# A change to a kernel

A Trainium2 kernel in raw Bass. Each change is traced through the code before it is run; then its result is given, and at the end why.

## The inputs

From the reference program:

~~~python
kernel_name = 'mk_adaln_attn_ffn_d1_seqx_r8_0cfcb1'
~~~

The reference program's inputs, by name, type and shape:

~~~text
x: float32 [8, 128, 128]
cond_1024: float32 [8, 128]
L0_cond_Wx: float32 [128, 128]
L0_cond_Wh: float32 [128, 128]
L0_cond_b: float32 [128]
L0_attn_latent_w: float32 [128, 36]
L0_attn_latent_b: float32 [36]
L0_attn_Wd_w: float32 [16, 128, 36]
L0_attn_Wd_b: float32 [16, 36]
L0_attn_out_w: float32 [576, 128]
L0_attn_out_b: float32 [128]
L0_cond2_conv_b: float32 [128]
L0_cond2_Wp: float32 [128, 128]
L0_cond2_bp: float32 [128]
L0_cond2_Ws: float32 [128, 64]
L0_cond2_bs: float32 [64]
L0_cond2_A_log: float32 [64]
L0_cond2_dt_log: float32 [64]
L0_cond2_Wo: float32 [64, 128]
L0_cond2_bo: float32 [128]
L0_ffn_Wqkv: float32 [6, 128, 3072]
L0_ffn_q_scale: float32 [6, 64]
L0_ffn_k_scale: float32 [6, 64]
L0_ffn_Wo: float32 [6, 1024, 128]
L0_ffn_ln_g: float32 [6, 128]
L0_ffn_ln_b: float32 [6, 128]
L0_ffn_W1: float32 [6, 128, 682]
L0_ffn_b1: float32 [6, 682]
L0_ffn_W2: float32 [6, 341, 128]
L0_ffn_b2: float32 [6, 128]
~~~

## The kernel

This version passes the check below. Parts that the changes do not touch are left out, as marked.

~~~python
from contextlib import ExitStack
import concourse.bass as bass
import numpy as np
from concourse import mybir
ALU = mybir.AluOpType
ACT = mybir.ActivationFunctionType
AX_X = mybir.AxisListType.X
F32 = mybir.dt.float32
BF16 = mybir.dt.bfloat16
F32R = mybir.dt.float32r
I32 = mybir.dt.int32
P = 128
NB = 8
T = 128
D = 128
MASKED = -1e30
AH, AL = 16, 36
ODD = 64
SN = 64
HT_AT = 3
DEPTH, FH, FD, WIN = 6, 16, 64, 32
INNER = FH * FD
# ... lines 23 to 27 left out
BANK = 512
TANH_CLAMP = 7.99881172180175781
SMALL_SQ = float(np.float32(0.0004) * np.float32(0.0004))
TANH_N = (-2.76076847742355e-16, 2.00018790482477e-13, -8.60467152213735e-11, 5.12229709037114e-08,
          1.48572235717979e-05, 6.37261928875436e-04, 4.89352455891786e-03)
TANH_Q = (1.19825839466702e-06, 1.18534705686654e-04, 2.26843463243900e-03, 4.89352518554385e-03)
# ... lines 34 to 42 stand in the diff
RING = 4
def constants():
    half = np.arange(0, FD, 2, dtype=np.float32)
# ... lines 46 to 50 left out
    scale = (base[None, :] ** power[:, None]).astype(np.float32)
    cos, sin = np.cos(freqs), np.sin(freqs)
    rot = [np.concatenate(a, 1) for a in (
        (SCORE_SCALE * cos * scale, SCORE_SCALE * cos * scale), (SCORE_SCALE * sin * scale, -SCORE_SCALE * sin * scale),
        (cos / scale, cos / scale), (sin / scale, -sin / scale))]
# ... lines 56 to 72 left out
def program(nc, A, out):
    ctx = ExitStack()
    with ctx:
        def sb(name, shape, dt=F32):
            return ctx.enter_context(nc.sbuf_tensor(name, shape, dt))
        def sem(name):
            return ctx.enter_context(nc.semaphore(name))
        bank = ctx.enter_context(nc.psum_tensor("bank", [P, 8, BANK], F32))
        eye = sb("eye", [P, P])
# ... lines 82 to 89 left out
        wh = sb("wh", [D, D])
        rnn_b = sb("rnn_b", [D, 1])
# ... lines 92 to 108 left out
        qkv_w = sb("qkv_w", [D, 2, 3 * INNER])
# ... lines 110 to 121 left out
        X = sb("X", [P, NB, D])
# ... lines 123 to 125 left out
        prob = sb("prob", [P, FH * T])
# ... lines 127 to 145 left out
        small = sb("small", [SN, 8])
# ... lines 147 to 173 left out
        def own(which, *shape):
            size, at = int(np.prod(shape)), own_at[which]
            own_at[which] = at + size
            flat = bank[:, OWN_BANKS[which], at:at + size]
            if len(shape) == 1:
                return flat
            names = "abc"[:len(shape)]
            return flat.rearrange("p (%s) -> p %s" % (" ".join(names), " ".join(names)),
# ... lines 182 to 188 stand in the diff
        f_guess = own(0, NB, 3, 4)
        c_upper = sb("c_upper", [P, NB, 3, 3])
# ... lines 191 to 202 left out
        h_now = sb("h_now", [P, NB])
# ... lines 204 to 209 left out
        tri = [tile[:] for tile in (qT, kT)]
        guess_x = b1[:].rearrange("p a n -> p (a n)")[:, 0:NB * (D + 1)].rearrange("p (n k) -> p n k", k=D + 1)
# ... lines 212 to 220 stand in the diff
        in_att = sem("in_att")
        in_gate = sem("in_gate")
# ... lines 223 to 234 left out
        w_split = sem("w_split")
        rnn_op = sem("rnn_op")
# ... lines 237 to 243 stand in the diff
        diag_x_ready = [sem("diag_x%d" % half) for half in range(2)]
        zeros_ready = sem("zeros_ready")
# ... lines 246 to 250 left out
        x_scanned = sem("x_scanned")
        less_guess = sem("less_guess_x")
# ... lines 253 to 255 left out
        sum_ready = [sem("sum_h"), sem("sum_x")]
        h_made = sem("h_made")
        h_static = sem("h_static")
        own_const = sem("own_const")
# ... lines 260 to 267 stand in the diff
        a_kvT = sem("a_kvT")
        a_kn = sem("a_kn")
# ... lines 270 to 352 left out
        def value(eng, x):
            return x if isinstance(x, int) else eng.snap(x)
# ... lines 355 to 364 left out
        def _(sp):
# ... lines 366 to 370 left out
            sp.dma_start(wh[:], A["L0_cond_Wh"]).then_inc(in_rnn, 16)
            sp.dma_start(rnn_b[:], column("L0_cond_b")).then_inc(in_rnn, 16)
# ... lines 373 to 399 left out
            for src, dst in (("L0_ffn_ln_g", ln_g), ("L0_ffn_ln_b", ln_b)):
                sp.dma_start(dst[:], A[src].rearrange("l c -> c l"), allow_slow_non_contiguous=True).then_inc(in_gate, 16)
            def load_layer(layer, half):
# ... lines 403 to 412 left out
                ):
                    sp.dma_start(dst, src).then_inc(in_w, 16)
            def send_diagonals_x(step, slot):
                for d in range(2):
                    src = x_part[d][:, step, :] if isinstance(step, int) else x_part[d][:, bass.ds(step, 1), :].rearrange(
                        "p a n -> p (a n)")
                    dst = bass.AP(ring.tensor, (slot * P * 2 + d) * NB * D, [[2 * NB * D + 1, P], [D, NB], [1, 1]])
                    sp.dma_start(dst, src.unsqueeze(2), allow_slow_non_contiguous=True).then_inc(diag_x_sent, 16)
            def bring_diagonals_x(slot, half):
                rows = slice(4 * half, 4 * half + 4)
                sp.dma_start(diag[1][:, :, rows, :].bitcast(F32), ring[slot][:, :, rows, :]).then_inc(diag_x_ready[half], 16)
# ... lines 424 to 428 left out
            sp.wait_ge(x_split, 1)
# ... lines 430 to 441 left out
            sp.wait_ge(rest_ready[1], 1)
            bring_diagonals_x(1, 0)
            with sp.Fori(0, T // RING) as turn:
                for u in range(RING):
                    t = RING * turn + u
                    sp.wait_ge(rest_ready[1], value(sp, 2 * t + 2))
                    bring_diagonals_x((u + 1) % RING, 1)
                    sp.wait_ge(rest_ready[1], value(sp, 2 * t + 3))
                    bring_diagonals_x((u + 2) % RING, 0)
# ... lines 451 to 458 stand in the diff
            for layer in range(2, DEPTH):
                sp.wait_ge(in_w, LAYER_LOADS * layer)
# ... lines 461 to 466 left out
        def _(pool):
            for tile in (f_add[:], rest_seq, fix_add):
                pool.memset(tile, 0.0)
            pool.memset(xT[:, T:T + 2, :], 0.0)
# ... lines 471 to 477 stand in the diff
            for block_, series in enumerate(BLOCKS):
                if block_ != 1:
# ... lines 480 to 486 left out
            pool.memset(guess_x[:, :, 0:1], OFFSET).then_inc(rnn_const, 1)
# ... lines 488 to 504 left out
            for layer in range(DEPTH):
                for n in range(2):
                    pool.tensor_tensor(rope_l[:, layer, 2 * n:2 * n + 2, :], rope[:, 2 * n:2 * n + 2, :],
                                       qk_scale[:, n, layer, :].unsqueeze(1).to_broadcast([P, 2, FD]), ALU.mult)
            pool.wait_ge(cond_ready, 1)
            for k in range(NB):
                pool.tensor_scalar(conv_w[:, k, :], wp[:], condT[:, k:k + 1], None, ALU.mult)
            def triangle(n, src, half, done):
                rows = slice(4 * half, 4 * half + 4)
                pool.tensor_tensor(tri[n][:, rows, :], upto[:].unsqueeze(1).to_broadcast([P, 4, D]),
                                   src[:, rows].unsqueeze(2).to_broadcast([P, 4, D]), ALU.mult).then_inc(done, 1)
            def place_sums_x(half, count):
# ... lines 517 to 534 stand in the diff
            pool.tensor_scalar(minus_eye, eye[:], -1.0, None, ALU.mult).then_inc(rnn_const, 1)
            pool.wait_ge(xT_sb, 2)
            for half in range(2):
# ... lines 538 to 542 left out
            with pool.Fori(0, T) as t:
                this, two = value(pool, t + 1), value(pool, 2 * t)
                counts = [value(pool, two + n) for n in (1, 2, 3, 4)]
                pool.wait_ge(h_static, this)
                triangle(0, h_now[:], 1, tri_h_second)
                pool.wait_ge(split_h, this)
                diagonal(0, 0, 0, part[:, 0, 0:4], diag_upper_h)
# ... lines 550 to 556 stand in the diff
                    triangle(1, later, half, tri_x)
                pool.wait_ge(x_scanned, this)
                place_sums_x(0, counts[2])
                place_sums_x(1, counts[3])
            pool.wait_ge(h_static, T + 1)
            pool.tensor_copy(hT[:, :, T + HT_AT], h_now[:]).then_inc(h_ready, 1)
            pool.wait_ge(in_att, IN_ATT)
            pool.wait_ge(xT_pe, 2)
            pool.tensor_tensor(x_tok[:], x_tok[:], outb[:].unsqueeze(1).to_broadcast([P, NB, D]),
                               ALU.add).then_inc(pool_up, 1)
# ... lines 567 to 571 left out
            def slot(i, par, new, score, mid, old, ahead):
                def link(ins, semaphore, count):
                    ins.then_inc(semaphore, 1)
                    pool.wait_ge(semaphore, count)
                i = value(pool, i)
                def rotated(c):
# ... lines 578 to 582 left out
                    pool.tensor_tensor(o, c_, s_[:, :, ::-1, :], ALU.add).then_inc(rot_sum, 1)
# ... lines 584 to 591 left out
                def scaled(c):
                    pool.wait_ge(rot_sum, four + (c + 1))
                    pool.tensor_tensor(heads_of(qk[:, c, :], 8), heads_of(qk[:, c, :], 8),
                                       rs[:, c, :].unsqueeze(2).to_broadcast([P, 8, FD]),
                                       ALU.mult).then_inc(qk_ready, 1)
# ... lines 597 to 600 left out
                def add_bias():
                    half = place(pool, i - 2)[2]
                    pool.tensor_tensor(xmb[:, par, :], xm[:, par, :], one(b2, half), ALU.add).then_inc(xmb_ready, 1)
# ... lines 604 to 625 left out
        def _(act):
            act.wait_ge(xT_pe, 2)
            act.copy(xT[:, 0:T, 4:8].rearrange("c t b -> c b t"), heads_of(bank[:, 1, :], 4, T)).then_inc(xT_sb, 1)
            act.wait_ge(bp_pe, 1)
            act.activation(bpc[:], bank[:, 3, 0:1], ACT.Identity, bias=bp[:], scale=1.0).then_inc(bpc_ready, 1)
            def lower_h():
                for n in range(4, 8):
                    ins = act.activation(diag[0][:, 1, n, :], eye[:], ACT.Copy, scale=part[:, 1, n:n + 1])
                ins.then_inc(diag_lower_h[1], 1)
            def triangle_mid():
                for n in (2, 3):
                    ins = act.activation(tri[0][:, n, :], upto[:], ACT.Copy, scale=h_now[:, n:n + 1])
                ins.then_inc(tri_h_mid, 1)
            def take_sums_x(half, count):
                sums_ = bank[:, SUM_BANKS_X[half], :]
                act.wait_ge(sum_ready[1], count)
                act.activation(guess_x[:, 4 * half:4 * half + 4, 1:], sums_.rearrange("p (n k) -> p n k", k=D),
# ... lines 643 to 670 stand in the diff
            act.wait_ge(banks_begun, 1)
            for half in range(2):
# ... lines 673 to 675 left out
            with act.Fori(0, T) as t:
                this, two = value(act, t + 1), value(act, 2 * t)
# ... lines 678 to 694 stand in the diff
                place_rests_x(0, counts[2])
                place_rests_x(1, counts[3])
            def latent(i, par, new, mid, old, ahead):
# ... lines 698 to 700 left out
                def exp(n, sub):
                    act.wait_ge(a_sub, sub)
                    act.activation(prob[:, 1024 * n:1024 * n + 1024], prob[:, 1024 * n:1024 * n + 1024], ACT.Exp,
                                   scale=float(D // AH) ** -0.5).then_inc(a_exp, 1)
                def probs(c):
                    act.wait_ge(a_pT, four + (c - 3))
                    act.copy(probT[:, 4 * c:4 * c + 4, :], heads_of(bank[:, 4 + c % 2, :], 4, T)).then_inc(a_pTe, 1)
                if new:
                    act.wait_ge(a_kv, i + 1)
                    act.activation(kvT[:, par, :], bank[0:ODD + AL, 7, 0:T], ACT.Identity, bias=latb[:],
                                   scale=1.0).then_inc(a_kvT, 1)
                if mid:
                    exp(1, two)
                if new:
                    act.wait_ge(a_kn, i + 1)
                    act.copy(kv[:, par, 0:AL], bank[:, 7, T:T + AL]).then_inc(a_kna, 1)
# ... lines 717 to 719 left out
                if old:
                    act.wait_ge(a_x1T, i - 1)
                    act.copy(x1T[:, par, NB - 1:], bank[:, 1, 0:T]).then_inc(a_x1Te, 1)
# ... lines 723 to 726 left out
                    act.activation(one(gate_c, b), bank[SN:2 * SN, 0, 0:T], ACT.Tanh, bias=bpc[SN:2 * SN, :],
                                   scale=1.0).then_inc(g_pre, 1)
# ... lines 729 to 733 left out
                if mid:
                    for c in (0, 1):
                        act.wait_ge(a_pv, two + (c - 1))
                        act.copy(attT[:, 4 * c:4 * c + 4, :], heads_of(bank[:, 6 + c, :], 4, T)).then_inc(a_zTe, 1)
# ... lines 738 to 743 left out
            act.activation(gate_e[:], gate_e[:], ACT.Exp, scale=-1.0).then_inc(g_a, 1)
            act.wait_ge(g_a, 2)
            act.activation(gate_e[:], gate_e[:], ACT.Ln, bias=1.0).then_inc(g_a, 1)
            def bring(unit, par):
                act.wait_ge(x_ready, unit + 1)
                act.copy(xs[:, par, :], one(X, place(act, unit)[0])).then_inc(xs_ready, 1)
            def shifted(unit, par):
                act.wait_ge(xT_ready, unit + 1)
                act.copy(xsT[0:64, par, :], bank[0:64, 4, 0:T])
                act.copy(xsT[64:128, par, 1:T], bank[64:128, 4, 0:T - 1]).then_inc(xsT_ready, 1)
            def slot(i, par, new, score, mid, old, ahead):
# ... lines 755 to 762 left out
                def values(c):
# ... lines 764 to 766 left out
                    act.copy(v_tok[:, par, 8 * c:8 * c + 8, :], heads_of(bank[:, c, :], 8)).then_inc(v_ready, 1)
                def probs(c):
                    act.wait_ge(pT_ready[c % 2], two + (c // 2 - 3))
                    act.copy(probT[:, 4 * c:4 * c + 4, :], heads_of(bank[:, 4 + c % 2, :], 4, T)).then_inc(
                        pT_copied[c % 2], 1)
                def turned(c):
                    act.wait_ge(qkT_ready[c % 2], two + (c // 2 - 1))
                    dst = (qT, kT)[c % 2]
                    h = 4 * (c // 2)
                    act.copy(dst[:, h:h + 4, :], heads_of(bank[:, 4 + c % 2, :], 4, T)).then_inc(qkT_copied[c % 2], 1)
# ... lines 777 to 790 left out
                def normed():
                    layer = place(act, i - 3)[1]
                    act.wait_ge(xnT_ready, i - 2)
                    act.activation(xnT[:], bank[:, 6, 0:T], ACT.Identity, scale=ln_g[:, bass.ds(layer, 1)],
                                   bias=ln_b[:, bass.ds(layer, 1)]).then_inc(xnT_copied, 1)
# ... lines 796 to 801 left out
                def hidden():
                    act.wait_ge(hgT_ready, i - 2)
                    act.copy(hgT[:, 0:2, :], heads_of(bank[:, 7, 0:2 * T], 2, T))
                    act.copy(hgT[0:FI - 256, 2, :], bank[0:FI - 256, 7, 2 * T:3 * T]).then_inc(hgT_copied, 1)
# ... lines 806 to 852 left out
            act.copy(warm[:], eye[:, 0:2]).then_inc(warm_ready, 1)
# ... lines 854 to 856 left out
        def _(dve):
# ... lines 858 to 875 left out
            count = [0]
            def step(ins):
                count[0] += 1
                ins.then_inc(rnn_op, 1)
                return count[0]
            def after(n):
                dve.wait_ge(rnn_op, n)
            def upper(dst, src):
                return step(dve.tensor_scalar(dst.bitcast(I32), src.bitcast(I32), UPPER, None, ALU.bitwise_and))
            def tt(dst, a, b, op):
                return step(dve.tensor_tensor(dst, a, b, op))
            def open_step(this):
                dve.wait_ge(h_made, this)
                dve.tensor_copy(h_now[:], h_own).then_inc(h_static, 1)
                dve.tensor_tensor(tri[0][:, 0:2, :], upto[:].unsqueeze(1).to_broadcast([P, 2, D]),
                                  h_own[:, 0:2].unsqueeze(2).to_broadcast([P, 2, D]), ALU.mult).then_inc(tri_h_first, 1)
                n_u = upper(part[:, 0, :], h_own)
# ... lines 893 to 910 stand in the diff
            def tanh():
                xc, big, q0_big, xt = (q_tmp[:, n, :] for n in range(4))
                cells = [P, NB, 3, 3]
                n_x = step(dve.tensor_scalar(clamped, pre, TANH_CLAMP, -TANH_CLAMP, ALU.min, ALU.max))
                n_x = step(dve.tensor_scalar(xc, pre, TANH_CLAMP, -TANH_CLAMP, ALU.min, ALU.max))
                after(n_x)
                one_, other = (a.unsqueeze(2).unsqueeze(3).to_broadcast(cells) for a in (clamped, xc))
                n_z = tt(f_keep[:, :, :, 1:4], one_, other, ALU.mult)
                n_w = tt(fix_keep[:, :, :, 1:10:3], one_, other, ALU.mult)
                after(n_z)
                z = f_keep[:, :, 0, 1]
                n_f = step(dve.tensor_tensor_scan(
                    f_guess.rearrange("p n a k -> p (n a k)"), f_keep.rearrange("p n a k -> p (n a k)"),
                    f_add[:].rearrange("p n a k -> p (n a k)"), 0.0, ALU.mult, ALU.add))
# ... lines 925 to 934 left out
                halves = f_part[:].rearrange("p (n a k) c -> p n a k c", a=3, k=3)
                n_h = upper(halves[:, :, :, :, 0], low)
# ... lines 937 to 955 left out
                n_h = upper(quot_part[:, :, 0], nq)
# ... lines 957 to 972 left out
                tt(q_seq[:, :, 0], clamped, fix_trace[:, :, 1, 8], ALU.mult)
                after(tt(q_seq[:, :, 5], nq, fix_trace[:, :, 2, 9], ALU.mult))
                dve.tensor_tensor_scan(
                    q_trace.rearrange("p n k -> p (n k)"), q_keep.rearrange("p n k -> p (n k)"),
                    q_seq[:].rearrange("p n k -> p (n k)"), 0.0, ALU.mult, ALU.add).then_inc(h_made, 1)
# ... lines 978 to 980 left out
            for n, w in enumerate((wh, wx)):
                w_upper = w_tmp[:, n, :]
                after(upper(w_upper, w[:]))
                dve.tensor_copy(w_part[:, n, 0], w_upper)
                dve.tensor_tensor(w_part[:, n, 1], w[:], w_upper, ALU.subtract).then_inc(w_split, 1)
# ... lines 986 to 992 stand in the diff
                dve.sem_clear(rnn_op)
                for u in range(UNROLL):
# ... lines 995 to 1017 stand in the diff
                scores = bank[:, 2:4, :].rearrange("p a (h t) -> p (a h) t", t=T)
                dve.wait_ge(ready, count + 1)
                dve.tensor_reduce(mx[:, n, :], scores, AX_X, ALU.max).then_inc(done_max, 1)
                dve.wait_ge(done_max, count + 1)
                dve.tensor_tensor(prob[:, 1024 * n:1024 * n + 1024].rearrange("p (h t) -> p h t", t=T), scores,
                                  mx[:, n, :].unsqueeze(2).to_broadcast([P, 8, T]), ALU.subtract).then_inc(done_sub, 1)
            def latent(i, par, new, mid, old, ahead):
                i = value(dve, i)
                two = value(dve, 2 * i)
                def normalise_latent(n):
                    rows = prob[:, 1024 * n:1024 * n + 1024].rearrange("p (h t) -> p h t", t=T)
                    count = two + (n - 1)
                    dve.wait_ge(a_exp, count)
                    dve.tensor_reduce(den[:, n, :], rows, AX_X, ALU.add).then_inc(a_den, 1)
                    dve.wait_ge(a_den, count)
                    dve.reciprocal(rden[:, 8 * n:8 * n + 8], den[:, n, :]).then_inc(a_rd, 1)
                    dve.wait_ge(a_rd, count)
                    dve.tensor_tensor(rows, rows, rden[:, 8 * n:8 * n + 8].unsqueeze(2).to_broadcast([P, 8, T]),
                                      ALU.mult).then_inc(a_norm, 1)
                if mid:
                    normalise_latent(0)
                if new:
                    for c in (0, 1):
                        dve.wait_ge(a_q, 2 * i + (c + 1))
                        dve.tensor_tensor(qT[0:ODD + AL, 4 * c:4 * c + 4, :], heads_of(bank[0:ODD + AL, c, :], 4, T),
                                          wdb[:, 4 * c:4 * c + 4].unsqueeze(2).to_broadcast([ODD + AL, 4, T]),
                                          ALU.add).then_inc(a_qT, 1)
# ... lines 1045 to 1049 left out
                if mid:
# ... lines 1051 to 1054 left out
                    dve.tensor_tensor(x1s[:, 1 - par, :], bank[:, 6, 0:D], one(x_tok, j), ALU.add).then_inc(a_x1, 1)
# ... lines 1056 to 1077 left out
            dve.tensor_copy(small[:, 2:3], small[:, 1:2]).then_inc(g_y, 1)
            for c in (0, 1):
                dve.wait_ge(g_out, c + 1)
                dve.tensor_tensor(X[:, 4 * c:4 * c + 4, :], heads_of(bank[:, c, :], 4, D),
                                  bo2[:].unsqueeze(1).to_broadcast([P, 4, D]), ALU.add).then_inc(x_ready, NB // 2)
            def slot(i, par, new, score, mid, old, ahead):
# ... lines 1084 to 1087 left out
                def rotate(c):
# ... lines 1089 to 1092 left out
                    for n, dst in ((0, rot_c), (1, rot_s)):
                        table = rope_l[:, bass.ds(layer, 1), 2 * (c % 2) + n, :]
                        ins = dve.tensor_tensor(heads_of(dst[:, c % 2, :], 8), head, table.to_broadcast([P, 8, FD]),
                                                ALU.mult)
                    ins.then_inc(rot_ready, 1)
                def squares(c):
                    dve.tensor_reduce(ss[:, c, :], heads_of(sq[:, c % 2, :], 8), AX_X, ALU.add).then_inc(ss_ready, 1)
# ... lines 1100 to 1105 left out
                def subtract():
# ... lines 1107 to 1118 left out
                def normalise(n):
                    dve.wait_ge(s_rden[n], i)
                    dve.tensor_tensor(rows_of(n), rows_of(n),
                                      rden[:, 8 * n:8 * n + 8].unsqueeze(2).to_broadcast([P, 8, T]),
                                      ALU.mult).then_inc(p_ready, 1)
                two = value(dve, 2 * i)
                if old:
                    batch_k, _, half_k = place(dve, i - 3)
                    bias = one(b1, half_k)
                    count = value(dve, 2 * i - 5)
                if mid:
                    mine = xm[:, par, :]
                def gate_bias():
                    dve.wait_ge(hg_ready, count)
                    dve.tensor_tensor(gate_in[:], bank[:, 7, 0:FI], bias[:, FI:2 * FI], ALU.add).then_inc(gate_ready, 1)
                def value_bias():
                    dve.wait_ge(hg_ready, count + 1)
                    dve.tensor_tensor(bank[:, 6, 0:FI], bank[:, 6, 0:FI], bias[:, 0:FI], ALU.add).then_inc(val_ready, 1)
                def gated():
                    dve.wait_ge(val_ready, i - 2)
                    dve.wait_ge(gelu_ready, i - 2)
                    dve.tensor_tensor(hg[:], bank[:, 6, 0:FI], gate_g[:], ALU.mult).then_inc(mul_ready, 1)
                def add_attended():
                    dve.wait_ge(o_ready, i - 1)
                    dve.tensor_tensor(mine, bank[:, 6, 0:D], one(X, place(dve, i - 2)[0]), ALU.add).then_inc(xm_ready, 1)
# ... lines 1144 to 1151 left out
                def add_hidden():
                    dve.wait_ge(y_ready, i - 2)
                    dve.wait_ge(xmb_ready, i - 2)
                    dve.tensor_tensor(one(X, batch_k), bank[:, 7, 0:D], xmb[:, 1 - par, :], ALU.add).then_inc(x_ready, 1)
                def norm():
                    dve.wait_ge(rstd_ready, i - 1)
                    dve.tensor_scalar(xn[:, 0:64], mine[:, 0:64], mv[:, 0:1], rstd[:, 1:2], ALU.subtract, ALU.mult)
                    dve.tensor_scalar(xn[:, 64:128], bank[:, 6, 0:64], mv[:, 0:1], rstd[:, 1:2], ALU.subtract,
                                      ALU.mult).then_inc(xn_ready, 1)
# ... lines 1161 to 1198 left out
                if score:
                    normalise(1)
# ... lines 1201 to 1212 stand in the diff
            pe.wait_ge(in_x, 64)
            for half in range(2):
                for b in range(4):
                    ins = pe.transpose(bank[:, half, b * T:(b + 1) * T], x_tok[:, 4 * half + b, :], eye[:])
                ins.then_inc(xT_pe, 1)
            pe.transpose(bank[:, 2, 0:NB], cond[:], eye[0:NB, 0:NB]).then_inc(cond_pe, 1)
            pe.wait_ge(in_const, IN_CONST)
            pe.matmul(bank[:, 3, 0:1], wp[:], conv_b[:], start=True, stop=True).then_inc(bp_pe, 1)
            def times(dst, n, w, d, a, b):
                return pe.matmul(dst, w_part[:, n, w], diag[n][:, d, a:b, :].rearrange("p n k -> p (n k)"),
                                 start=False, stop=True, skip_group_check=True)
            def sums_x(half, count):
                pe.wait_ge(tri_x, count)
# ... lines 1226 to 1236 stand in the diff
                a, b = 4 * half, 4 * half + 4
                at = bank[:, REST_BANKS_X[half], :]
                rows = at.rearrange("p (n k) -> p n k", k=D)
                pe.wait_ge(guessed, count)
                pe.wait_ge(less_guess, count)
                pe.matmul(rows, eye[:], guess_x[:, a:b, 0:D], start=False, stop=True, skip_group_check=True)
# ... lines 1243 to 1246 left out
                ins.then_inc(rest_ready[1], 1)
# ... lines 1248 to 1252 left out
            for bnk in REST_BANKS_X:
                ins = pe.matmul(bank[:, bnk, :], eye[:], x_tok[:, 0:4, :].rearrange("p n k -> p (n k)"), start=True, stop=True)
# ... lines 1255 to 1259 left out
            offset_h()
            with pe.Fori(0, T) as t:
# ... lines 1262 to 1293 stand in the diff
                    ins = pe.transpose(dst[:, m * T:(m + 1) * T], src[:, cols + m * P:cols + (m + 1) * P], eye[:])
                ins.then_inc(done, 1)
            def prob_block(h):
                return 1024 * (h // 8) + 512 * (h % 2) + P * (h % 8 // 2)
            def probs_transposed(c, done):
                for m in range(4):
                    at = prob_block(4 * c + m)
                    ins = pe.transpose(bank[:, 4 + c % 2, m * T:(m + 1) * T], prob[:, at:at + P], eye[:])
                ins.then_inc(done, 1)
            def mask(which):
                for bnk in (2, 3):
                    pe.matmul(bank[:, bnk, :], eye16[:], masks[:, which, :], start=True, stop=True)
            def scores(n, q, k, width, done):
                for m in range(4):
                    for odd in (0, 1):
                        rows = slice(64 * odd, 64 * odd + width)
                        ins = pe.matmul(bank[:, 2 + odd, m * T:(m + 1) * T], q[rows, 4 * n + m, :], k(rows, 4 * n + m),
                                        start=False, stop=True, skip_group_check=True)
                ins.then_inc(done, 1)
            def latent(i, par, new, mid, old, ahead):
# ... lines 1314 to 1330 left out
                if new:
# ... lines 1332 to 1345 left out
                    pe.transpose(bank[:, 7, T:T + ODD + AL], kvT[:, par, :], eye[0:ODD + AL, 0:ODD + AL]).then_inc(
# ... lines 1347 to 1352 left out
                if old:
# ... lines 1354 to 1356 left out
                    pe.transpose(bank[:, 1, 0:T], x1s[:, par, :], eye[:]).then_inc(a_x1T, 1)
# ... lines 1358 to 1387 left out
            pe.wait_ge(pool_up, 3)
            pe.wait_ge(h_ready, T + 1)
# ... lines 1390 to 1396 stand in the diff
            for half in range(2):
                for b in range(4):
# ... lines 1399 to 1401 left out
            def turn(unit, par):
                pe.wait_ge(xs_ready, unit + 1)
                pe.transpose(bank[:, 4, 0:T], xs[:, par, :], eye[:]).then_inc(xT_ready, 1)
            def slot(i, par, new, score, mid, old, ahead):
# ... lines 1406 to 1445 left out
                def all_scores(n):
                    for which in range(2):
                        pe.wait_ge(qkT_copied[which], two + (n - 1))
# ... lines 1449 to 1475 left out
                def turn_normed():
                    pe.wait_ge(xn_ready, i - 2)
                    pe.transpose(bank[:, 6, 0:T], xn[:], eye[:]).then_inc(xnT_ready, 1)
# ... lines 1479 to 1577 left out
~~~

## The check

Each version is built for the chip and then run in the instruction-level simulator with its race detector on. The run must end, and the outputs must be finite and agree with the reference within bounds. A version can fail by a data race, a semaphore race, a deadlock, NaN or inf, wrong values, a read of memory that it has not written, or a refusal by the build. The simulator fills memory that was never written with NaN and refuses most reads of bytes that still belong to an earlier tile.

## Change 1, to the kernel above

~~~diff
--- before.py
+++ after.py
@@ -34,9 +34,10 @@
 BLOCKS = (TANH_N[0:4], TANH_N[3:7], TANH_Q)
 CLEAR = ((0, 0, 0), (0, 2, 5), (0, 3, 8))
 UPPER = -4096
-REST_BANKS_H, REST_BANKS_X = (2, 3), (4, 6)
+REST_BANKS_H, GUESS_BANKS_H, MINUS_BANKS_H = (0, 3), (1, 4), (2, 5)
 SUM_BANKS_X = REST_BANKS_H
-OWN_BANKS = (5, 7)
+REST_BANKS_X = MINUS_BANKS_H
+OWN_BANKS = (6, 7)
 Q_TERMS = 7
 OFFSET = 12.0
 UNROLL = 4
@@ -182,7 +183,7 @@
                                   **dict(zip(names[1:], shape[1:])))
         pre = own(0, NB)
         offset = sb("offset", [P, 2])
-        offset16 = sb("offset16", [1, D + BANK], BF16)
+        offset16 = sb("offset16", [1, 2 * D + BANK], BF16)
         signs = sb("signs", [P, 2])
         f_keep = own(0, NB, 3, 4)
         f_add = sb("f_add", [P, NB, 3, 4])
@@ -212,9 +213,14 @@
         x_part = [tile[:].rearrange("p b c -> p (b c)").rearrange("p (t n) -> p t n", n=NB) for tile in (X, X1)]
         w_tmp = qk[:, 0:2, 0:D]
         minus_eye = qk[:, 2, 0:P]
-        adds = [qkv_w[:, n, :].rearrange("p (n i c) -> p n i c", n=NB, c=3) for n in range(2)]
-        bias_at = [tile[:, :, D - 1, 2] for tile in adds]
-        chain = [qkv_w[:, n, :].rearrange("p (n i) -> p n i", n=NB) for n in range(2)]
+        adds = qkv_w[:, 1, :].rearrange("p (n i c) -> p n i c", n=NB, c=3)
+        bias_at = adds[:, :, D - 1, 2]
+        chain = qkv_w[:, 1, :].rearrange("p (n i) -> p n i", n=NB)
+        guess_h = qkv_w[:, 0, 0:NB * D].rearrange("p (n k) -> p n k", n=NB)
+        def bank_rows(which):
+            return bank[:, which, :].rearrange("p (n k) -> p n k", k=D)
+        minus_h = [bank_rows(which) for which in MINUS_BANKS_H]
+        links_h = [bank[:, first:first + 3, :].rearrange("p c (n k) -> p n k c", k=D) for first in REST_BANKS_H]
         ring = nc.dram_tensor('diag_ring', (RING, P, 2, NB, D), F32, kind='Internal').ap()
         in_x = sem("in_x")
         in_rnn = sem("in_rnn")
@@ -237,7 +243,7 @@
         h_ready = sem("h_ready")
         split_h = sem("split_h")
         x_split = sem("x_split")
-        guess_placed = sem("guess_placed_h")
+        guess_copied = sem("guess_copied_h")
         minus_placed = [sem("minus_placed_h%d" % half) for half in range(2)]
         diag_upper_h = sem("diag_upper_h")
         diag_lower_h = [sem("diag_lower_h%d" % half) for half in range(2)]
@@ -260,8 +266,10 @@
         guessed = sem("guessed_x")
         diff_ready = sem("diff_h")
         rest_ready = [sem("rest_h"), sem("rest_x")]
-        rest_placed = [sem("rest_placed_h"), sem("rest_placed_x")]
-        sum_placed = [sem("sum_placed_h"), sem("sum_placed_x")]
+        rest_placed_x = sem("rest_placed_x")
+        sum_placed_x = sem("sum_placed_x")
+        x_folded = sem("x_folded")
+        h_folded = sem("h_folded")
         a_q = sem("a_q")
         a_qT = sem("a_qT")
         a_kv = sem("a_kv")
@@ -451,8 +459,8 @@
                     sp.wait_ge(diag_x_sent, value(sp, 32 * t + 32 * RING))
                     send_diagonals_x(value(sp, (t + RING) % T), u)
             sp.wait_ge(h_ready, T + 1)
-            sp.wait_ge(rest_placed[1], 2 * T + 2)
-            sp.wait_ge(sum_placed[1], 2 * T + 2)
+            sp.wait_ge(rest_placed_x, 2 * T + 2)
+            sp.wait_ge(sum_placed_x, 2 * T + 2)
             load_layer(0, 0)
             sp.wait_ge(in_w, LAYER_LOADS)
             load_layer(1, 1)
@@ -471,7 +479,8 @@
             pool.memset(offset[:, 0:1], -OFFSET)
             pool.memset(offset[:, 1:2], OFFSET)
             pool.memset(offset16[:, 0:D], 1.0)
-            pool.memset(offset16[:, D:], OFFSET)
+            pool.memset(offset16[:, D:2 * D], -1.0)
+            pool.memset(offset16[:, 2 * D:], OFFSET)
             pool.memset(signs[:, 0:1], 1.0)
             pool.memset(signs[:, 1:2], -1.0).then_inc(rnn_const, 1)
             pool.wait_ge(rnn_const, 1)
@@ -517,18 +526,14 @@
                 rows = slice(4 * half, 4 * half + 4)
                 src = guess_x[:, rows, 1:]
                 pool.wait_ge(guessed, count)
-                pool.tensor_tensor(adds[1][:, rows, :, 1], src,
+                pool.tensor_tensor(adds[:, rows, :, 1], src,
                                    offset[:, 0:1].unsqueeze(2).to_broadcast([P, 4, D]), ALU.add)
-                pool.tensor_scalar(adds[1][:, rows, 0:D - 1, 2], src[:, :, 0:D - 1], -1.0, OFFSET, ALU.mult, ALU.add).then_inc(
-                    sum_placed[1], 1)
+                pool.tensor_scalar(adds[:, rows, 0:D - 1, 2], src[:, :, 0:D - 1], -1.0, OFFSET, ALU.mult, ALU.add).then_inc(
+                    sum_placed_x, 1)
             def diagonal(n, d, half, values, done):
                 rows = slice(4 * half, 4 * half + 4)
                 pool.tensor_tensor(diag[n][:, d, rows, :], eye[:].unsqueeze(1).to_broadcast([P, 4, D]),
                                    values.unsqueeze(2).to_broadcast([P, 4, D]), ALU.mult).then_inc(done, 1)
-            def minus_h(count):
-                pool.wait_ge(guess_placed, count)
-                pool.tensor_tensor(adds[0][:, 0:4, 0:D - 1, 2], adds[0][:, 0:4, 0:D - 1, 1],
-                                   signs[:, 1:2].unsqueeze(2).to_broadcast([P, 4, D - 1]), ALU.mult).then_inc(minus_placed[0], 1)
             def at_step(m):
                 return xT[:, bass.ds(m, 1), :].rearrange("p a n -> p (a n)")
             pool.wait_ge(in_x, 64)
@@ -550,7 +555,6 @@
                 diagonal(0, 1, 0, part[:, 1, 0:4], diag_lower_h[0])
                 diagonal(0, 0, 1, part[:, 0, 4:8], diag_upper_h)
                 pool.tensor_copy(hT[:, :, bass.ds(value(pool, t + HT_AT), 1)].rearrange("p n a -> p (n a)"), h_now[:]).then_inc(h_ready, 1)
-                minus_h(counts[0])
                 later = at_step(value(pool, t + 2))
                 for half in range(2):
                     pool.wait_ge(sum_ready[1], counts[2 + half])
@@ -643,28 +647,19 @@
                                ACT.Identity, bias=offset[:, 1:2], scale=1.0).then_inc(guessed, 1)
                 act.activation(bank[:, REST_BANKS_X[half], :], sums_, ACT.Identity, bias=offset[:, 0:1],
                                scale=-1.0).then_inc(less_guess, 1)
-            def place_guess_h(half, count):
+            def copy_guess_h(half, count):
                 act.wait_ge(sum_ready[0], count)
-                act.activation(adds[0][:, 4 * half:4 * half + 4, :, 1], bank[:, half, :].rearrange("p (n k) -> p n k", k=D),
-                               ACT.Identity, bias=offset[:, 0:1], scale=1.0).then_inc(guess_placed, 1)
+                act.copy(guess_h[:, 4 * half:4 * half + 4, :], bank_rows(GUESS_BANKS_H[half])).then_inc(guess_copied, 1)
             def less_guess_of_h():
-                act.activation(bank[:, REST_BANKS_H[1], :], bank[:, 1, :], ACT.Identity, bias=offset[:, 1:2],
+                act.activation(bank[:, REST_BANKS_H[1], :], bank[:, GUESS_BANKS_H[1], :], ACT.Copy,
                                scale=-1.0).then_inc(less_guess_h, 1)
-            def place_minus_h():
-                act.activation(adds[0][:, 4:8, 0:D - 1, 2],
-                               bank[:, 1, :].rearrange("p (n k) -> p n k", k=D)[:, :, 0:D - 1], ACT.Identity,
-                               bias=offset[:, 1:2], scale=-1.0).then_inc(minus_placed[1], 1)
+            def place_minus_h(half):
+                act.activation(minus_h[half][:, :, 0:D - 1], bank_rows(GUESS_BANKS_H[half])[:, :, 0:D - 1], ACT.Copy,
+                               scale=-1.0).then_inc(minus_placed[half], 1)
             def place_rests_x(half, count):
                 act.wait_ge(rest_ready[1], count)
-                act.copy(adds[1][:, 4 * half:4 * half + 4, :, 0],
-                         bank[:, REST_BANKS_X[half], :].rearrange("p (n i) -> p n i", i=D)).then_inc(rest_placed[1], 1)
-            def place_rests_h(half, count):
-                act.wait_ge(rest_ready[0], count)
-                for m in range(2):
-                    rows = slice(4 * half + 2 * m, 4 * half + 2 * m + 2)
-                    act.copy(adds[0][:, rows, :, 0],
-                             bank[:, REST_BANKS_H[half], 2 * m * D:2 * m * D + 2 * D].rearrange(
-                                 "p (n i) -> p n i", i=D)).then_inc(rest_placed[0], 1)
+                act.copy(adds[:, 4 * half:4 * half + 4, :, 0],
+                         bank[:, REST_BANKS_X[half], :].rearrange("p (n i) -> p n i", i=D)).then_inc(rest_placed_x, 1)
             act.wait_ge(in_x, 64)
             act.wait_ge(rnn_const, 2)
             act.wait_ge(x_split, 1)
@@ -678,17 +673,19 @@
                 counts = [value(act, two + n) for n in (1, 2, 3, 4)]
                 act.wait_ge(h_static, this)
                 triangle_mid()
-                act.wait_ge(less_guess, counts[1])
-                place_guess_h(0, counts[0])
-                place_guess_h(1, counts[1])
-                less_guess_of_h()
                 act.wait_ge(split_h, this)
                 lower_h()
-                place_rests_h(0, counts[0])
-                place_minus_h()
-                place_rests_h(1, counts[1])
-                act.wait_ge(sum_placed[1], counts[1])
-                act.wait_ge(rest_placed[1], counts[1])
+                copy_guess_h(0, counts[0])
+                copy_guess_h(1, counts[1])
+                act.wait_ge(rest_placed_x, counts[1])
+                less_guess_of_h()
+                act.wait_ge(diff_ready, this)
+                act.wait_ge(x_folded, this)
+                place_minus_h(0)
+                act.wait_ge(x_scanned, this)
+                place_minus_h(1)
+                act.wait_ge(sum_placed_x, counts[1])
+                act.wait_ge(rest_placed_x, counts[1])
                 take_sums_x(0, counts[2])
                 take_sums_x(1, counts[3])
                 act.wait_ge(x_scanned, this)
@@ -893,18 +890,20 @@
                 after(n_u)
                 dve.tensor_tensor(part[:, 1, :], h_own, part[:, 0, :], ALU.subtract).then_inc(split_h, 1)
             def difference_h(half, count):
-                sums_ = bank[:, half, :].rearrange("p (n k) -> p n k", k=D)
-                dst = bank[:, REST_BANKS_H[half], :].rearrange("p (n k) -> p n k", k=D)
-                placed = adds[0][:, 4 * half:4 * half + 4, :, 1]
-                dve.wait_ge(guess_placed, count)
-                dve.tensor_scalar(dst[:, :, 0:1], sums_[:, :, 0:1], -1.0, OFFSET, ALU.mult, ALU.add)
-                dve.scalar_tensor_tensor(out=dst[:, :, 1:], in0=sums_[:, :, 0:D - 1], scalar=-OFFSET, in1=placed[:, :, 1:],
-                                         op0=ALU.add, op1=ALU.subtract).then_inc(diff_ready, 1)
-            def fold(n, a, b):
-                return dve.tensor_reduce((pre, bias_at[0])[n][:, a:b], chain[n][:, a:b, :], AX_X, ALU.add)
+                rows = slice(4 * half, 4 * half + 4)
+                dst = bank_rows(REST_BANKS_H[half])
+                dve.wait_ge(guess_copied, count)
+                dve.tensor_scalar(dst[:, :, 0:1], guess_h[:, rows, 0:1], -1.0, None, ALU.mult)
+                dve.tensor_tensor(dst[:, :, 1:], bank_rows(GUESS_BANKS_H[half])[:, :, 0:D - 1], guess_h[:, rows, 1:],
+                                  ALU.subtract).then_inc(diff_ready, 1)
+            def fold_x(half):
+                rows = slice(4 * half, 4 * half + 4)
+                return dve.tensor_reduce(minus_h[half][:, :, D - 1], chain[:, rows, :], AX_X, ALU.add)
+            def fold_h(half):
+                return dve.tensor_reduce(pre[:, 4 * half:4 * half + 4], links_h[half], mybir.AxisListType.XY, ALU.add)
             def placed_x(halves):
-                dve.wait_ge(rest_placed[1], halves)
-                dve.wait_ge(sum_placed[1], halves)
+                dve.wait_ge(rest_placed_x, halves)
+                dve.wait_ge(sum_placed_x, halves)
             def products(dst, a, b):
                 return tt(dst, a.unsqueeze(3).to_broadcast([P, a.shape[1], 2, 2]),
                           b.unsqueeze(2).to_broadcast([P, a.shape[1], 2, 2]), ALU.mult)
@@ -986,7 +985,7 @@
             dve.wait_ge(xT_sb, 2)
             after(upper(x_part[0], xT[:, 0:T, :]))
             dve.tensor_tensor(x_part[1], xT[:, 0:T, :], x_part[0], ALU.subtract).then_inc(x_split, 1)
-            dve.tensor_copy(bias_at[1], rnn_b[:].to_broadcast([P, NB])).then_inc(x_split, 1)
+            dve.tensor_copy(bias_at, rnn_b[:].to_broadcast([P, NB])).then_inc(x_split, 1)
             open_step(1)
             with dve.Fori(0, T // UNROLL) as turn:
                 count[0] = 0
@@ -995,23 +994,17 @@
                     t = UNROLL * turn + u
                     this, two = value(dve, t + 1), value(dve, 2 * t)
                     counts = [value(dve, two + n) for n in (1, 2, 3, 4)]
-                    quarters = [value(dve, 4 * t + n) for n in (1, 2, 3, 4)]
-                    def placed_h(m):
-                        dve.wait_ge(rest_placed[0], quarters[m])
-                        if m % 2 == 0:
-                            dve.wait_ge(minus_placed[m // 2], this)
                     placed_x(counts[0])
-                    n_x = step(fold(1, 0, 4))
+                    fold_x(0).then_inc(x_folded, 1)
                     difference_h(0, counts[0])
                     placed_x(counts[1])
-                    fold(1, 4, 8).then_inc(x_scanned, 1)
-                    after(n_x)
-                    for m in range(4):
-                        placed_h(m)
-                        if m == 2:
-                            dve.wait_ge(x_scanned, this)
-                        n_h = step(fold(0, 2 * m, 2 * m + 2))
-                    after(n_h)
+                    fold_x(1).then_inc(x_scanned, 1)
+                    for half, done in ((0, x_folded), (1, x_scanned)):
+                        dve.wait_ge(done, this)
+                        dve.wait_ge(rest_ready[0], counts[half])
+                        dve.wait_ge(minus_placed[half], this)
+                        fold_h(half).then_inc(h_folded, 1)
+                    dve.wait_ge(h_folded, counts[1])
                     tanh()
                     open_step(value(dve, t + 2))
             def maxima(n, ready, done_max, done_sub, count):
@@ -1201,12 +1194,6 @@
             slots(dve, UNITS, 4, slot)
             dve.wait_ge(a_kept, NB)
             dve.wait_ge(x_ready, NB + UNITS)
-            dve.tensor_reduce(small[:, 0:2], bank[0:SN, 0:3, 0:2 * D].rearrange("p c (n k) -> p n k c", k=D),
-                              mybir.AxisListType.XY, ALU.add)
-            dve.tensor_reduce(small[:, 2:4], bank[0:SN, 0:6:2, 0:2 * D].rearrange("p c (n k) -> p n k c", k=D),
-                              mybir.AxisListType.XY, ALU.add)
-            dve.tensor_reduce(small[:, 4:6], prob[0:SN, 0:6 * D].rearrange("p (c n k) -> p n k c", c=3, k=D),
-                              mybir.AxisListType.XY, ALU.add)
             dve.tensor_tensor(o_fin[:], X[:], X1[:], ALU.add).then_inc(fin_ready, 1)
         @block.tensor
         def _(pe):
@@ -1226,11 +1213,14 @@
                 pe.matmul(bank[:, SUM_BANKS_X[half], :], wx[:], tri[1][:, 4 * half:4 * half + 4, :].rearrange("p n k -> p (n k)"),
                           start=True, stop=True).then_inc(sum_ready[1], 1)
             def offset_h():
-                for half in range(2):
-                    pe.matmul(bank[:, half, :], offset16[:, 0:D], offset16[:, D:], start=True, stop=True,
+                for which in GUESS_BANKS_H:
+                    pe.matmul(bank[:, which, :], offset16[:, 0:D], offset16[:, 2 * D:], start=True, stop=True,
                               skip_group_check=True)
+            def less_offset_h(half):
+                return pe.matmul(bank[:, GUESS_BANKS_H[half], :], offset16[:, D:2 * D], offset16[:, 2 * D:], start=False,
+                                 stop=True, skip_group_check=True)
             def sums_h(half, a, b):
-                return pe.matmul(bank[:, half, (a - 4 * half) * D:(b - 4 * half) * D], wh[:],
+                return pe.matmul(bank[:, GUESS_BANKS_H[half], (a - 4 * half) * D:(b - 4 * half) * D], wh[:],
                                  tri[0][:, a:b, :].rearrange("p n k -> p (n k)"), start=False, stop=True,
                                  skip_group_check=True)
             def rests_x(half, count, landed):
@@ -1262,32 +1252,32 @@
                 this, two = value(pe, t + 1), value(pe, 2 * t)
                 counts = [value(pe, two + n) for n in (1, 2, 3, 4)]
                 landed = value(pe, 16 * t + 32)
-                quarters = [value(pe, 4 * t + n) for n in (2, 4)]
                 pe.wait_ge(tri_h_first, this)
                 sums_h(0, 0, 2)
                 pe.wait_ge(tri_h_mid, this)
-                sums_h(0, 2, 4).then_inc(sum_ready[0], 1)
+                sums_h(0, 2, 4)
+                less_offset_h(0).then_inc(sum_ready[0], 1)
                 pe.wait_ge(tri_h_second, this)
-                sums_h(1, 4, 8).then_inc(sum_ready[0], 1)
+                sums_h(1, 4, 8)
+                less_offset_h(1).then_inc(sum_ready[0], 1)
                 for half in range(2):
                     if half == 0:
                         pe.wait_ge(diff_ready, this)
                     else:
-                        pe.wait_ge(guess_placed, counts[1])
+                        pe.wait_ge(guess_copied, counts[1])
                         pe.wait_ge(less_guess_h, this)
-                        pe.matmul(bank[:, REST_BANKS_H[1], :].rearrange("p (n k) -> p n k", k=D)[:, :, 1:], eye[:],
-                                  adds[0][:, 4:8, 0:D - 1, 1], start=False, stop=True, skip_group_check=True)
+                        pe.matmul(bank_rows(REST_BANKS_H[1])[:, :, 1:], eye[:], guess_h[:, 4:8, 0:D - 1], start=False,
+                                  stop=True, skip_group_check=True)
                     for d, made, count in ((0, diag_upper_h, counts[half]), (1, diag_lower_h[half], this)):
                         pe.wait_ge(made, count)
                         for w in range(2):
                             ins = times(bank[:, REST_BANKS_H[half], :], 0, w, d, 4 * half, 4 * half + 4)
                     ins.then_inc(rest_ready[0], 1)
                 for half in range(2):
-                    pe.wait_ge(rest_placed[0], quarters[half])
+                    pe.wait_ge(h_folded, counts[half])
                     sums_x(half, counts[2 + half])
                 for half in range(2):
                     rests_x(half, counts[2 + half], landed)
-                pe.wait_ge(minus_placed[1], this)
                 offset_h()
             def transposed(dst, src, cols, n, done):
                 for m in range(n):
@@ -1390,7 +1380,7 @@
             pe.wait_ge(bpc_ready, 1)
             pe.wait_ge(diag_x_ready[0], 16 * T + 32)
             pe.wait_ge(diag_x_sent, 32 * (T + RING))
-            pe.wait_ge(rest_placed[1], 2 * T + 2)
+            pe.wait_ge(rest_placed_x, 2 * T + 2)
             pe.wait_ge(tri_h_first, T + 1)
             slots(pe, NB, 3, latent)
             pe.wait_ge(g_y, 1)
~~~

### Trace

1. Hunks in order.
- Constants: REST_H (0,3), GUESS_H (1,4), MINUS_H (2,5); SUM_X equals REST_H, REST_X equals MINUS_H, OWN is (6,7).
- `offset16` grows by D bf16, 256 B.
- `adds`, `bias_at` and `chain` keep only the x half; `guess_h` takes `qkv_w[:, 0, 0:1024]`; `links_h` views three banks.
- Semaphores: four list entries become `rest_placed_x`, `sum_placed_x`, `x_folded`, `h_folded`; `guess_placed` becomes `guess_copied`.
- Pool: a -1.0 memset is added and `minus_h(count)` is removed.
- Act: guess copies, -guess into MINUS banks, reordered loop.
- DVE: `fold_x` writes PSUM column D-1, `fold_h` reduces three banks; the `small` reductions go.
- PE: `less_offset_h`, new banks, `h_folded` waits; the `minus_placed[1]` wait goes.

2. Does the arithmetic still form the same chain? `offset_h` starts bank 1 with 12, `sums_h` adds, and `less_offset_h` adds 1 × -1.0 × 12 over all 512 columns. `guess_h` is thus the rounded sum, as `sums - 12` was. Half 0: `difference_h` puts -g[0] in column 0 and g[k-1]-g[k] in the others, and `times` accumulates. Half 1: `less_guess_of_h` puts -g, and the eye matmul adds g[k-1] in columns 1 on. The links are (rest, guess, -guess), with the last third link holding the x fold: the old `adds` order. `"p c (n k) -> p n k c"` with XY walks k, then c, like the old 384-long row. The Trainium skill does not give the element order of an XY reduce.

3. Operand rules. `fold_h` has free dims 4, 128, 3, and the Trainium skill's advanced details allow one instruction to read several PSUM banks. `difference_h` has one PSUM input, `bank_rows(GUESS...)`, and an SBUF `guess_h`, so the limit of one PSUM tensor input on VectorE holds. Its PSUM output and that of `fold_x` are fp32. Pool writes `offset16` in SBUF only. `guess_h` and `eye` are fp32 for the matmul. `minus_h` is now a list and the Pool function of that name is gone.

4. has_written bits. Rest matmuls with `start=False` add onto engine-written data only if bits are set. Banks 2 and 5 get `start=True` from the full-width `x_tok` matmul; later writes there in the recurrence never start again. Banks 0 and 3 get full `start=True` from `sums_x`, first before the loop (`rests_x` needs its results) and then each trip. Banks 1 and 4 get it from `offset_h`. Every accumulation therefore finds set bits.

5. Trip t=0, banks 2 and 5. `placed_x(1)` requires half 0 rests copied from bank 2 by Act; only then `fold_x(0)` writes its column 127. `fold_x(1)` follows `placed_x(2)` for bank 5. Act's `place_minus_h(0)` waits `diff_ready` 1, so DVE has left bank 1, and `x_folded` 1, so DVE has left bank 2. `place_minus_h(1)` waits `x_scanned` 1 before bank 5. No two engines meet there.

6. Could `fold_h` meet another engine? `fold_h(0)` reads banks 0–2 after `x_folded` 1, `rest_ready[0]` 1 and `minus_placed[0]` 1. Meanwhile PE may write 3, and Act may read 4 and write 5. `fold_h(1)` reads 3–5 after `x_scanned` 1, `rest_ready[0]` 2, `minus_placed[1]` 1. PE may then be in bank 0 for `sums_x(0)` after `h_folded` 1, and Act's `take_sums_x(0)` reads 0 and writes 2: disjoint. `sums_x(1)` needs `h_folded` 2, so `take_sums_x(1)` reaches bank 5 only afterwards.

7. The removed wait before `offset_h`: PE restarts banks 1 and 4. Their last readers are `place_minus_h(1)` and the folds; `h_folded` 2t+2 implies `minus_placed[1]` t+1. That value is awaited before `sums_x(1)`, so the removed wait is covered.

8. Act's moved `lower_h` overwrites `diag[0][:, 1, 4:8]` before any current `sum_ready` wait. At t=1, `split_h` 2 comes from `open_step(2)`, after `fold_h(1)` of t=0 waited `rest_ready[0]` 2; PE had finished reading. The write of bank 3 by `less_guess_of_h` waits `rest_placed_x` 4, whose rests required PE to wait `guessed` and `less_guess`, so the old reads of bank 3 are finished. `guess_h` is overwritten only after `sum_ready[0]` 3, which follows the earlier PE reads; DVE's reads precede `diff_ready` 1.

9. Counts and deadlock. Middle trip t=64: Act emits `guess_copied` 129 and 130, DVE waits 129, PE 130. `x_folded` 65, `x_scanned` 65, `minus_placed` 65 and `h_folded` 129, 130 match. Act's wait on `rest_placed_x` 130 meets its own earlier increments, given two from the prologue (left out). Last trip t=127: `h_folded` 256, and `rest_placed_x` ends at 2T+2 = 258. DVE's x folds and difference precede its waits on minus, and Act needs only those folds and difference, so no cycle forms. Dropping the `step` for `n_x` keeps `rnn_op` consistent, since counts are generated at emission; tanh now opens behind `h_folded` 2t+2.

10. The prologue: does the start matmul into bank 2 overwrite the `cond` transpose before it is read? Formerly REST_X used 4 and 6, and bank 2 was first reused by `sums_x` behind `tri_x`, which Pool makes after `cond_ready`. Now the `x_tok` matmul comes first. The reader of bank 2 and PE's waits just before that matmul are left out. The visible Act prologue does not read it and Pool cannot, so DVE must read it. Were `w_split`, issued by the strictly FIFO DVE, awaited among those lines, the read would be ordered. The printed code neither closes this nor shows a fault.

11. Other prologue banks. Bank 0 (x half 0) is reused by `sums_x` behind `tri_x`, and Pool waits `xT_sb` 2 before that. Bank 3 holds bp as before. Bank 1 was already an `offset_h` target; bank 4 is free.

12. The exit. PE waits `rest_placed_x` 258 before `latent` masks bank 2, so Act's last bank 2 and 5 reads are done. OWN's move from 5 to 6 matters for the last `h_own` reads; which own bank holds `h_own` is not printed. Bank 7's relation is unchanged, and bank 6's first visible latent consumers follow probabilities that DVE normalises after `open_step(T+1)`. SBUF growth is 256 B, and net semaphore growth is zero.

13. Weighing. No printed line yields a certain fault. The riskiest new access is the three-bank `fold_h` read, closed by `rest_ready[0]`, `minus_placed[half]` and the x-fold wait together. The residual risks are the unseen ordering on bank 2 in the prologue, which would be a race, and XY summation order, which would show as wrong values. The forecast is a pass.

Verdict before the run: it passes the check (chance of passing: 80 in 100).

### Result

The version failed with a data race.

~~~text
RaceCondition: Single-core race (core 0)
WRITE(h_now) without proper synchronization with prior op READ(h_now) which is Pool instruction #94, but this WRITE is only synchronized with Pool instructions through #93.
Prior Instruction I-412 :  PL TensorCopy out=[dt.float32@hT_set:R[Pool_tmp_417][[1056, 128], [132, 8]]] in=[dt.float32@h_now_set:[[8, 128], [1, 8]]]  update:S[h_ready]++1
Current Instruction I-2038 : DVE TensorCopy wait:S[h_made]>=R[DVE_tmp_2035] out=[dt.float32@h_now_set:[[8, 128], [1, 8]]] in=[dt.float32@bank_set+3294:[[4096, 128], [7, 8]]]  update:S[h_static]++1
~~~

## Trying a fix

The message sets the DVE copy I-2038, `dve.tensor_copy(h_now[:], h_own)` in `open_step`, against Pool #94, the copy of `h_now[:]` into `hT`. Pool increments `diag_upper_h` for the second half, then makes that copy. PE's rests wait on `diag_upper_h`, and DVE waits on `rest_ready[0]`, so DVE is ordered only through Pool #93. Formerly `minus_h(counts[0])` came after the copy on Pool and raised `minus_placed[0]`, which DVE awaited; change 1 deleted it, and Act now raises that semaphore without waiting for the copy. `h_made` comes from DVE itself. A repair has to order each trip's copy before the next write of `h_now`. The copy already increments `h_ready`, to t+1 in trip t, so a wait for `this` ahead of `open_step` names exactly this reader and leaves Pool's order alone.

~~~diff
--- before.py
+++ after.py
@@ -1007,4 +1007,5 @@
                     dve.wait_ge(h_folded, counts[1])
                     tanh()
+                    dve.wait_ge(h_ready, this)
                     open_step(value(dve, t + 2))
             def maxima(n, ready, done_max, done_sub, count):
~~~

The wait for `h_ready` t+1 puts Pool's copy before the overwrite. Pool's next increment needs `h_static` t+2, raised after the wait, so the count is safe. The copy itself needs only `h_static` and `split_h` of its own trip, so no cycle forms. The other readers of `h_now` are covered through PE by the triangles. What remains is a fault hidden so far, at the exit into the attention banks or in the XY summation order. Chance of passing: 83 in 100.

The patched version passed the check.

The pass confirms that the wait on `h_ready` orders the copy before the overwrite, and that the check shows no second fault; the patched version was not run on a chip. The patch cures the fault and adds only the order that the buffer needs. It gives up no part of the change and no permissible overlap. The pass does not prove any single hunk, or the order of the XY sums, on its own.

## Why change 1 failed

A buffer may be overwritten only after each of its readers on other engines has finished, and a wait orders no more than the work behind the increments that it counts. In `open_step`, the wait on `h_made` counts DVE's own scan and so says nothing of Pool. Before the change, DVE's wait on `minus_placed[0]` counted a Pool increment made after the copy.

A chip is exposed too: the Trainium skill's architecture page says that engines run in parallel unless a semaphore stands between them. A late copy would store the next step's state in `hT` (not run).

The trace in hindsight. Step 7 listed one removed wait, PE's `minus_placed[1]`, and closed it. Steps 1 and 3 noted only that the Pool function `minus_h` was gone. No step asked what DVE's surviving `dve.wait_ge(minus_placed[half], this)` had ordered while Pool made the increment for half 0. It was taken as an order on the -guess data alone.

The printed Pool loop has the copy of `h_now` immediately before the removed `minus_h(counts[0])`. Following `h_ready` shows no visible DVE wait on it in the recurrence. Step 8 used `open_step` to clear Act's `diag` write, yet no step tested the `h_now` write there against Pool. Step 13's list of residual risks, bank 2 in the prologue and XY order, left out the hazard that failed; neither of the two stopped the patched version from passing. Its statement that no printed line yields a certain fault passed over these printed lines.

Step 12 left open which bank holds `h_own`: the message's offset 3294 lies in bank 6, since 6 × 512 = 3072.

To carry over. When a semaphore's increment moves to another engine, list every earlier access of the old engine that its wait also ordered, and see that a remaining or a new wait still orders each one that conflicts with later work.
